# A change to a kernel

A Trainium2 kernel in Tile for eight cores. Each change is traced through the code before it is run; then its result is given, and at the end why.

## The inputs

From the reference program:

~~~python
kernel_name = 'mk_adaln_d1_jaxref_r8_50773b'
~~~

The reference program's inputs, by name, type and shape, before any split over the cores:

~~~text
L0_attn_hidden_states: bfloat16 [8, 512, 128]
L0_attn_in_proj_w: bfloat16 [128, 512]
L0_attn_conv_w: bfloat16 [256, 4]
L0_attn_conv_b: bfloat16 [256]
L0_attn_x_proj_w: bfloat16 [256, 96]
L0_attn_dt_proj_w: bfloat16 [64, 256]
L0_attn_dt_proj_b: bfloat16 [256]
L0_attn_dt_ln_w: bfloat16 [64]
L0_attn_b_ln_w: bfloat16 [16]
L0_attn_c_ln_w: bfloat16 [16]
L0_attn_A_log: bfloat16 [256, 16]
L0_attn_D_skip: bfloat16 [256]
L0_attn_out_proj_w: bfloat16 [256, 128]
L0_attn_input_ln_w: bfloat16 [128]
L0_attn_pre_moe_ln_w: bfloat16 [128]
L0_attn_gate_w: bfloat16 [128, 512]
L0_attn_up_w: bfloat16 [128, 512]
L0_attn_down_w: bfloat16 [512, 128]
L0_ffn_router_w: bfloat16 [160, 128]
L0_ffn_expert_bias: bfloat16 [160]
L0_ffn_w_gate: bfloat16 [160, 64, 128]
L0_ffn_w_down: bfloat16 [160, 128, 64]
L0_ffn_w_gate_shared: bfloat16 [64, 128]
L0_ffn_w_down_shared: bfloat16 [128, 64]
L0_c: bfloat16 [8, 128]
L0_wmod: bfloat16 [128, 768]
~~~

## The kernel

This version passes the check below. Parts that the changes do not touch are left out, as marked.

~~~python
import concourse.tile as tile
from concourse import mybir, bass
from concourse.masks import make_identity
F32 = mybir.dt.float32
BF = mybir.dt.bfloat16
ALU = mybir.AluOpType
AF = mybir.ActivationFunctionType
AX = mybir.AxisListType
ET = mybir.EngineType
CHUNKS = [256, 128, 128]
S = 512
NT = S // 128
NST = 16
NQ = 80
WK, NPB, NACC, NH1, NHS, NCMB = 4, 2, 2, 7, 5, 8
BS, BP, BM = [15.0, 7.5, 0.0], [32.0, 26.0, 20.0], [-14, -17, -20]
def input_shard_spec():
    ax = ("core_a", "core_b", "hbm")
    return {
        "L0_attn_hidden_states": (ax, None, None),
        "L0_c": (ax, None),
        "L0_ffn_w_gate": (ax, None, None),
        "L0_ffn_w_down": (ax, None, None),
    }
class Ring:
    def __init__(self, slots):
        self.slots = slots
        self.free = [(0.0, i) for i in range(len(slots))]
class Buf:
    def __init__(self, ring=None, view=None, t=None):
        self.ring, self.view, self.t = ring, view, t
        self.writers, self.readers, self.users = [], [], 0
        self.slot, self.end = None, 0.0
class Op:
    pass
SAME = {"PE": 0.0, "DVE": 0.08, "ACT": 0.15, "POOL": 0.1, "SP": 0.0}
class Sched:
    def __init__(self):
        self.ops = []
    def op(self, engs, fn, r=(), w=(), wd=(), lat=0.18, ts=None, after=(), bias=0.0, name=""):
        o = Op()
        o.engs, o.fn, o.lat, o.ts, o.bias, o.name = engs, fn, lat, ts, bias, name
        o.bufs = []
        for b in (*r, *w, *wd):
            if b not in o.bufs:
                o.bufs.append(b)
        deps = list(after)
        for b in r:
            deps += b.writers
        for b in w:
            deps += b.writers + b.readers
        o.deps = []
        for d in deps:
            if d is not None and d not in o.deps:
                o.deps.append(d)
        for b in r:
            b.readers.append(o)
        for b in (*w, *wd):
            b.writers.append(o)
        for b in o.bufs:
            b.users += 1
        o.idx = len(self.ops)
        o.succ, o.start = [], None
        for d in o.deps:
            d.succ.append(o)
        self.ops.append(o)
        return o
    def order(self):
        for o in reversed(self.ops):
            m = min(o.engs.values())
            o.rank = m + max([s.rank + o.lat for s in o.succ], default=0.0)
        for o in self.ops:
            o.rank += o.bias
            o.nd = len(o.deps)
            o.ready = 0.0
        engs = {e: 0.0 for e in ("PE", "DVE", "ACT", "POOL", "SP")}
        avail = {e: [] for e in engs}
        cur = {"ACT": "LE"}
        for o in self.ops:
            if o.nd == 0:
                for e in o.engs:
                    avail[e].append(o)
        out = []
        done = set()
        while len(out) < len(self.ops):
            best = None
            for e, tf in engs.items():
                cand = []
                for o in avail[e]:
                    t = o.ready
                    need = {}
                    for b in o.bufs:
                        if b.ring is not None and b.slot is None:
                            need[id(b.ring)] = (b.ring, need.get(id(b.ring), (None, 0))[1] + 1)
                    ok = True
                    for rg, k in need.values():
                        if len(rg.free) < k:
                            ok = False
                            break
                        t = max(t, sorted(rg.free)[k - 1][0])
                    if ok:
                        cand.append((max(t, tf), o))
                if not cand:
                    continue
                t0 = min(c[0] for c in cand)
                now = [c for c in cand if c[0] <= t0 + 0.02]
                def key(c):
                    o = c[1]
                    k = o.rank
                    if e == "ACT" and o.ts is not None and o.ts != cur["ACT"]:
                        k -= 1.5
                    return k
                t1, o = max(now, key=key)
                if len(o.engs) > 1:
                    alt = [x for x in o.engs if x != e][0]
                    fin = t1 + o.engs[e]
                    back = sum(p.engs[alt] for p in avail[alt] if p is not o and p.rank > o.rank and p.ready <= t1 and len(p.engs) == 1)
                    fa = max(engs[alt], o.ready) + back + o.engs[alt]
                    if fa < fin - 0.3 and engs[alt] <= fin:
                        others = [c for c in now if len(c[1].engs) == 1]
                        if others:
                            t1, o = max(others, key=key)
                        else:
                            t1 = max(t1, fa - o.engs[e] + 0.3)
                if best is None or t1 < best[0]:
                    best = (t1, e, o)
            if best is None:
                raise RuntimeError("no step can be placed: " + str([(p.name or p.fn.__qualname__.split(".")[-1] + str(p.fn.__code__.co_firstlineno), sorted(str(len(b.ring.slots)) for b in p.bufs if b.ring and b.slot is None)) for v in avail.values() for p in v][:60]))
            t, e, o = best
            c = o.engs[e]
            if e == "ACT" and o.ts is not None and o.ts != cur["ACT"]:
                c += 1.3
                cur["ACT"] = o.ts
            for b in o.bufs:
                if b.ring is not None and b.slot is None:
                    b.ring.free.sort()
                    b.slot = b.ring.free.pop(0)[1]
            o.start, o.end, o.eng = t, t + c, e
            engs[e] = t + c
            for x in o.engs:
                avail[x].remove(o)
            for b in o.bufs:
                b.users -= 1
                b.end = max(b.end, o.end + 0.1)
                if b.users == 0 and b.ring is not None:
                    b.ring.free.append((b.end, b.slot))
            for s in o.succ:
                s.nd -= 1
                l = SAME[e] if (e in s.engs and len(s.engs) == 1 and o.lat < 1.0) else o.lat
                s.ready = max(s.ready, o.end + l)
                if s.nd == 0:
                    for x in s.engs:
                        avail[x].append(s)
            out.append(o)
        self.makespan = max(engs.values())
        return out
    def issue(self, setter):
        cur = "LE"
        for o in self.order():
            if o.eng == "ACT" and o.ts is not None and o.ts != cur:
                setter(o.ts)
                cur = o.ts
            for b in o.bufs:
                if b.t is None:
                    b.t = b.view(b.ring.slots[b.slot])
            o.fn(o.eng)
def ca(n):
    return 0.06 + 0.00084 * n
def c2(n):
    return 0.06 + 0.00054 * n
def c1(n):
    return 0.07 + 0.00104 * n
def cp(n):
    return 0.08 + 0.0020 * n
def mm(n, k=1):
    return k * max(0.066, 0.00043 * n)
def kernel(tc, ins, outs):
    nc = tc.nc
    V, A, G, P = nc.vector, nc.scalar, nc.gpsimd, nc.tensor
    g = lambda k: ins["L0_attn_" + k][:]
    f = lambda k: ins["L0_ffn_" + k][:]
    ALL = [list(range(8))]
    NCH = len(CHUNKS)
    off = [sum(CHUNKS[:c]) for c in range(NCH)]
    blk = [o // 128 for o in off]
    TM = max(CHUNKS)
    E = {"DVE": V, "POOL": G, "ACT": A}
    with (
        tc.sbuf_pool(name="w", bufs=1) as wp,
        tc.psum_pool(name="ps", bufs=1) as pp,
        tc.tile_pool(name="dr", bufs=1, space=bass.MemoryType.DRAM) as dp,
    ):
        s = Sched()
        op = s.op
        def sb(name, shape, dt=BF):
            return Buf(t=wp.tile(shape, dt, name=name)[:])
        def ring(name, n, nbytes):
            return Ring([wp.tile([128, nbytes // 2], BF, name=f"{name}{i}")[:] for i in range(n)])
        def psring(name, n):
            return Ring([pp.tile([128, 512], F32, name=f"{name}{i}")[:] for i in range(n)])
        wk_r, pb_r, acc_r = psring("wk", WK), psring("pb", NPB), psring("acc", NACC)
# ... lines 202 to 207 left out
        def vw(shape, dt=BF):
            n = 1
            for x in shape[1:]:
                n *= x
            def go(a):
                if dt == BF and a.dtype != BF:
                    a = a.bitcast(BF)
                elif dt == F32 and a.dtype != F32:
                    a = a.bitcast(F32)
                a = a[0:shape[0], 0:n]
                if len(shape) == 3:
                    a = a.rearrange("p (a b) -> p a b", a=shape[1])
                elif len(shape) == 4:
                    a = a.rearrange("p (a b c) -> p a b c", a=shape[1], b=shape[2])
                return a
            return go
        def rb(rg, shape, dt=BF):
            return Buf(rg, vw(shape, dt))
# ... lines 226 to 229 left out
        A.preload_act_table_set("natural_log_exp_and_others")
        def load(b, src, nb=0, part=None, q="SP", lat=2.2):
            def go(e):
                eng = {"SP": nc.sync, "ACT": A, "POOL": G}[q]
                t = b.t if part is None else part(b.t)
                eng.dma_start(out=t, in_=src)
            return op({q: max(0.72, nb / 3.3e5)}, go, wd=[b], lat=lat, name="load")
        X = sb("X", [128, NT, 128])
# ... lines 238 to 251 left out
        load(econv, g("conv_w").rearrange("(o d) k -> o d k", o=1).to_broadcast([128, 256, 4]), 262144,
             part=lambda t: t[:, 0:1024].rearrange("p (o k) -> p o k", k=4))
        def vbc(name, src, n):
            b = sb(name, [128, n])
            load(b, src.rearrange("(o n) -> o n", o=1).to_broadcast([128, n]))
            return b
        def vec2(name, src):
            b = sb(name, [128, 2])
            load(b, src.rearrange("(a p) -> p a", p=128))
            return b
# ... lines 262 to 296 left out
        wdsn = sb("wdsn", [128, 64])
        load(wdsn, f("w_down_shared"))
        ident = wp.tile([128, 128], BF, name="ident")
        make_identity(nc, ident[:])
        identf = wp.tile([128, 128], F32, name="identf")
        G.tensor_copy(identf[:], ident[:])
        def const(name, v, n=1, dt=F32, p=128):
            t = wp.tile([p, n], dt, name=name)
            V.memset(t[:], v)
            return t
        eps5 = const("eps5", 1e-5)
        eps6 = const("eps6", 1e-6)
        mhalf = const("mhalf", -0.5, 4)
        ones1 = const("ones1", 1.0, 128, BF, 1)
        h2T = sb("h2T", [128, 3 + S])
        V.memset(h2T.t[:, 0:3], 0.0)
        zs = sb("zs", [128, 2, S])
        warm = zs.t[:, 0, :]
        V.memset(warm, 0.0)
        es = sb("es", [128, 1], F32)
        op({"ACT": .2}, lambda e: A.activation(es.t, ccol.t, AF.Exp, scale=-1.0), r=[ccol], w=[es], ts="LE")
        Am = sb("Am", [128, 2, NST], F32)
        op({"ACT": .2}, lambda e: A.activation(Am.t, alog.t, AF.Exp), r=[alog], w=[Am], ts="LE")
        bs = sb("bs", [128, NT, 6], F32)
        mv = sb("mv", [128, NT, 2], F32)
        def bn(e):
            for j in range(NT):
                V.bn_stats(bs.t[:, j, :], X.t[:, j, :])
            for j in range(NT):
                V.bn_aggr(mv.t[:, j, :], bs.t[:, j, :])
        op({"DVE": 1.2}, bn, r=[X], w=[mv])
        r1 = sb("r1", [128, NT], F32)
        lt = sb("lt", [128, 16], F32)
        def rstd(out, src, eps, n, view=None):
            def go(e):
                i_ = view(src.t) if view else src.t
                A.activation(out.t, i_, AF.Ln, bias=eps[:])
                A.activation(out.t, out.t, AF.Exp, scale=-0.5)
            return op({"ACT": .42}, go, r=[src], w=[out], ts="LE")
        rstd(r1, mv, eps5, NT, lambda t: t[:, :, 1])
        sc = sb("sc", [128, 1])
        scb = sb("scb", [128, 128])
        def scf(e):
            V.tensor_scalar(es.t, es.t, 1.0, None, op0=ALU.add)
            V.reciprocal(es.t, es.t)
            V.tensor_tensor(sc.t, es.t, ccol.t, op=ALU.mult)
            V.tensor_copy(scb.t, sc.t.to_broadcast([128, 128]))
        op({"DVE": .7}, scf, r=[ccol], w=[es, sc, scb])
        op({"DVE": .1}, lambda e: V.tensor_scalar(Am.t, Am.t, -1.0, None, op0=ALU.mult), w=[Am])
        mtok = rb(wk_r, [128, 512], F32)
        def modmm(e):
            P.matmul(mtok.t[:, 0:384], scb.t, wmod.t[:, 0:384], start=True, stop=True)
            for i in range(3):
                P.matmul(mtok.t[:, 384 + i:385 + i], wmod.t[:, 384 + 128 * i:512 + 128 * i], sc.t, start=True, stop=True)
        modop = op({"PE": .6}, modmm, r=[scb, sc, wmod], w=[mtok])
        wps = rb(wk_r, [128, 512], F32)
        def warmup(e):
            for _ in range(10):
                P.matmul(wps.t, ident[:], warm, start=True, stop=True)
# ... lines 356 to 360 left out
                def adf(e, q=q, b=b, n4=n4):
                    G.affine_select(b.t[:, n4:n4 + 4, :], Am.t[:, q, n4:n4 + 4].unsqueeze(2).to_broadcast([128, 4, 128]),
                                    pattern=[[0, 4], [-1, 128]], compare_op=ALU.is_equal, fill=0.0, base=0, channel_multiplier=1)
# ... lines 364 to 369 left out
        op({"DVE": .2}, lambda e: V.tensor_scalar(mod1.t, mtok.t[:, 128:256], 1.0, None, op0=ALU.add), r=[mtok], w=[mod1])
        op({"ACT": .17}, lambda e: A.copy(mod0.t, mtok.t[:, 0:128]), r=[mtok], w=[mod0])
        def cpm(e):
            A.copy(mod2.t, mtok.t[:, 256:384])
            A.copy(m3f.t, mtok.t[:, 384:387])
# ... lines 375 to 380 left out
            def x1f(e, c=c):
                for j in (2 * c, 2 * c + 1):
                    V.tensor_scalar(xn.t[:, j, :], X.t[:, j, :], mv.t[:, j, 0:1], r1.t[:, j:j + 1], op0=ALU.subtract, op1=ALU.mult)
# ... lines 384 to 386 left out
            def x2f(e, c=c):
                sl = slice(2 * c, 2 * c + 2)
                V.tensor_tensor(xn.t[:, sl, :], xn.t[:, sl, :], mod1.t.unsqueeze(1).to_broadcast([128, 2, 128]), op=ALU.mult)
                V.tensor_tensor(hh.t[:, sl, :], xn.t[:, sl, :], mod0.t.unsqueeze(1).to_broadcast([128, 2, 128]), op=ALU.add)
            op({"DVE": .78}, x2f, r=[xn, mod1, mod0], wd=[hh, hp])
            def sqf(e, c=c):
                for j in (2 * c, 2 * c + 1):
                    A.activation(jk.t, hh.t[:, j, :], AF.Square, scale=128 ** -0.5, accum_out=ms.t[:, j:j + 1])
            op({"ACT": .45}, sqf, r=[hp], wd=[ms])
        r2 = sb("r2", [128, NT], F32)
        r2op = rstd(r2, ms, eps6, NT)
        lnf = sb("lnf", [128, 1], F32)
        op({"DVE": .07, "POOL": .12}, lambda e: E[e].tensor_copy(lnf.t, lnw.t), r=[lnw], w=[lnf])
        for k in range(4):
            def wkf(e, k=k):
                cw_ = econv.t[:, 0:1024].rearrange("p (o k) -> p o k", k=4)
                E[e].scalar_tensor_tensor(econv.t[:, 1024 + 256 * k:1280 + 256 * k], inw.t[:, 0:256], lnf.t, cw_[:, :, k], op0=ALU.mult, op1=ALU.mult)
            op({"DVE": .34}, wkf, r=[inw, lnf], wd=[econv], after=[econv.writers[0]])
        inz = sb("inz", [128, 256])
        op({"DVE": .2, "POOL": .6}, lambda e: E[e].tensor_scalar(inz.t, inw.t[:, 256:512], lnf.t, None, op0=ALU.mult), r=[inw, lnf], w=[inz])
        h2 = rb(h1_r, [128, NT, 128])
        for j in range(NT):
            def h2f(e, j=j):
                if e == "DVE":
                    V.tensor_scalar(h2.t[:, j, :], hh.t[:, j, :], r2.t[:, j:j + 1], None, op0=ALU.mult)
                else:
                    A.activation(h2.t[:, j, :], hh.t[:, j, :], AF.Copy, scale=r2.t[:, j:j + 1])
            op({"DVE": .19, "ACT": .25}, h2f, r=[hh, r2], wd=[h2])
        pth = rb(wk_r, [128, NT, 128])
        def h2t(e):
            for j in range(NT):
                P.transpose(pth.t[:, j, :], h2.t[:, j, :], ident[:])
        op({"PE": .4}, h2t, r=[h2], w=[pth])
        for c in range(NCH):
            def h2e(e, c=c):
                o, nb_ = 3 + off[c], CHUNKS[c] // 128
                V.tensor_copy(h2T.t[:, o:o + CHUNKS[c]].rearrange("h (p j) -> h j p", j=nb_), pth.t[:, blk[c]:blk[c] + nb_, :])
            op({"DVE": .33}, h2e, r=[pth], wd=[h2T])
        convbf = sb("convbf", [128, 2], F32)
        op({"DVE": .07}, lambda e: V.tensor_copy(convbf.t, convb.t), r=[convb], w=[convbf])
        xcb = sb("xc", [128, 2, S])
        xcs = [Buf(t=xcb.t), Buf(t=xcb.t)]
        zops = []
        for d in range(2):
            yc = rb(wk_r, [128, S], F32)
            def ycf(e, d=d, yc=yc):
                for k in range(4):
                    P.matmul(yc.t, econv.t[:, 1024 + 256 * k + 128 * d:1152 + 256 * k + 128 * d], h2T.t[:, k:k + S], start=(k == 0), stop=(k == 3))
            op({"PE": 1.0}, ycf, r=[econv, h2T], w=[yc])
            zops.append(op({"ACT": .5}, lambda e, d=d, yc=yc: A.activation(xcb.t[:, d, :], yc.t, AF.Silu, bias=convbf.t[:, d:d + 1]),
                           r=[yc, convbf], w=[xcs[d]], ts="SI", after=[r2op]))
        for d in range(2):
            zp = rb(wk_r, [128, S], F32)
            op({"PE": .25}, lambda e, d=d, zp=zp: P.matmul(zp.t, inz.t[:, 128 * d:128 * d + 128], h2T.t[:, 3:3 + S], start=True, stop=True),
               r=[inz, h2T], w=[zp])
            zops.append(op({"ACT": .48}, lambda e, d=d, zp=zp: A.activation(zs.t[:, d, :], zp.t, AF.Silu), r=[zp], wd=[zs], ts="SI", after=[r2op]))
        dtbf = sb("dtbf", [128, 2], F32)
        op({"DVE": .07}, lambda e: V.tensor_copy(dtbf.t, dtb.t), r=[dtb], w=[dtbf])
        dtlnf = sb("dtlnf", [64, 1], F32)
        op({"DVE": .07}, lambda e: V.tensor_copy(dtlnf.t, dtlnw.t), r=[dtlnw], w=[dtlnf])
        dtws = sb("dtws", [64, 256])
        op({"DVE": .2}, lambda e: V.tensor_scalar(dtws.t, dtw.t, dtlnf.t, None, op0=ALU.mult), r=[dtw, dtlnf], w=[dtws])
        bc = sb("bc", [128, 1, NST], F32)
        op({"DVE": .1}, lambda e: V.tensor_tensor(bc.t[:, 0, :], blw.t, clw.t, op=ALU.mult), r=[blw, clw], w=[bc])
        dskf = sb("dskf", [128, 2], F32)
        op({"DVE": .07}, lambda e: V.tensor_copy(dskf.t, dsk.t), r=[dsk], w=[dskf])
        dD = sb("dD", [128, 2, 128])
        for d in range(2):
            op({"DVE": .17, "POOL": .57}, lambda e, d=d: E[e].tensor_scalar(dD.t[:, d, :], ident[:], dskf.t[:, d:d + 1], None, op0=ALU.mult), r=[dskf], wd=[dD])
        def clampg(buf, x, n, bias=0.0):
            sg = sb("sg%d" % n, [128, n], F32)
            ab = sb("ab%d" % n, [128, n], F32)
            def go(e):
                t = x(buf.t)
                G.tensor_scalar(sg.t, t, 0.0, 2.0, op0=ALU.is_ge, op1=ALU.mult)
                G.tensor_scalar(sg.t, sg.t, -1.0, None, op0=ALU.add)
                G.tensor_tensor(ab.t, sg.t, t, op=ALU.mult)
                G.tensor_scalar(ab.t, ab.t, 0.25, None, op0=ALU.max)
                G.tensor_tensor(t, ab.t, sg.t, op=ALU.mult)
            op({"POOL": 2.4 if n > 1 else 1.0}, go, w=[buf])
        clampg(mod2, lambda t: t, 128)
        clampg(m3f, lambda t: t[:, 2:3], 1)
        op({"POOL": .2}, lambda e: G.tensor_scalar(m3f.t[:, 1:2], m3f.t[:, 1:2], 1.0, None, op0=ALU.add), w=[m3f])
        pjp = rb(wk_r, [128, NT, 96], F32)
        for d in range(2):
            pass
        def pjf(e):
            for j in range(NT):
                for d in range(2):
                    P.matmul(pjp.t[:, j, :], xcb.t[:, d, 128 * j:128 * j + 128], xpw.t[:, d, :], start=(d == 0), stop=(d == 1))
        op({"PE": .4}, pjf, r=[xpw, xcs[0], xcs[1]], w=[pjp])
        pj = rb(h1_r, [128, NT, 96], F32)
        op({"DVE": .47}, lambda e: V.tensor_copy(pj.t, pjp.t), r=[pjp], w=[pj])
        sq = rb(h1_r, [128, NT, 96], F32)
        m3 = sb("m3", [128, NT, 3], F32)
        def sqm(e):
            V.scalar_tensor_tensor(sq.t[:, :, 0:64], pj.t[:, :, 0:64], 1.0 / 64, pj.t[:, :, 0:64], op0=ALU.mult, op1=ALU.mult)
            V.scalar_tensor_tensor(sq.t[:, :, 64:96], pj.t[:, :, 64:96], 1.0 / 16, pj.t[:, :, 64:96], op0=ALU.mult, op1=ALU.mult)
            V.tensor_reduce(m3.t[:, :, 0:1], sq.t[:, :, 0:64], axis=AX.X, op=ALU.add)
            V.tensor_reduce(m3.t[:, :, 1:3], sq.t[:, :, 64:96].rearrange("p j (g n) -> p j g n", g=2), axis=AX.X, op=ALU.add)
        op({"DVE": 1.1}, sqm, r=[pj], w=[sq, m3])
        r3 = sb("r3", [128, NT, 3], F32)
        def r3f(e):
            A.activation(r3.t, m3.t, AF.Ln, bias=eps6[:])
            A.activation(r3.t, r3.t, AF.Exp, scale=-0.5)
        r3op = op({"ACT": .42}, r3f, r=[m3], w=[r3], ts="LE", after=zops)
        dtn = rb(hs_r, [128, NT, 64])
        Bn = sb("Bn", [128, NT, NST])
        Cb = sb("Cb", [128, NT, NST])
        Cn = sb("Cn", [128, NT, NST], F32)
        op({"DVE": .36}, lambda e: V.tensor_tensor(dtn.t, pj.t[:, :, 0:64], r3.t[:, :, 0:1].to_broadcast([128, NT, 64]), op=ALU.mult), r=[pj, r3], w=[dtn])
        op({"DVE": .15}, lambda e: V.tensor_tensor(Bn.t, pj.t[:, :, 64:80], r3.t[:, :, 1:2].to_broadcast([128, NT, NST]), op=ALU.mult), r=[pj, r3], w=[Bn])
        def cbf(e):
            V.tensor_tensor(Cn.t, pj.t[:, :, 80:96], r3.t[:, :, 2:3].to_broadcast([128, NT, NST]), op=ALU.mult)
            V.tensor_tensor(Cb.t, Cn.t, bc.t.to_broadcast([128, NT, NST]), op=ALU.mult)
        op({"DVE": .35}, cbf, r=[pj, r3, bc], w=[Cn, Cb])
        ptd = rb(wk_r, [64, S])
        def ptdf(e):
            for j in range(NT):
                P.transpose(ptd.t[:, 128 * j:128 * j + 128], dtn.t[:, j, :], ident[:])
        op({"PE": .4}, ptdf, r=[dtn], w=[ptd])
        dtnT = rb(hs_r, [64, S])
        op({"DVE": .33}, lambda e: V.tensor_copy(dtnT.t, ptd.t), r=[ptd], w=[dtnT])
# ... lines 510 to 512 left out
        for d in range(2):
            vp = rb(wk_r, [128, S], F32)
            op({"PE": .25}, lambda e, d=d, vp=vp: P.matmul(vp.t, dtws.t[:, 128 * d:128 * d + 128], dtnT.t, start=True, stop=True), r=[dtws, dtnT], w=[vp])
            spo.append(op({"ACT": .57}, lambda e, d=d, vp=vp: A.activation(dtvb.t[:, d, :], vp.t, AF.Softplus, bias=dtbf.t[:, d:d + 1]),
                          r=[vp, dtbf], w=[dtvs[d]], ts="SP", after=[r3op]))
        bds = []
        for j in range(NT):
            b = rb(cmb_r, [128, NST, 128])
            bds.append([b, [None] * 4])
        for n4 in range(0, NST, 4):
            for j in range(NT):
                b = bds[j][0]
                def bdf(e, j=j, b=b, n4=n4):
                    G.affine_select(b.t[:, n4:n4 + 4, :], Bn.t[:, j, n4:n4 + 4].unsqueeze(2).to_broadcast([128, 4, 128]),
                                    pattern=[[0, 4], [-1, 128]], compare_op=ALU.is_equal, fill=0.0, base=0, channel_multiplier=1)
# ... lines 528 to 532 left out
            op({"DVE": .34}, lambda e, d=d, dtx=dtx: V.tensor_tensor(dtx.t, dtvb.t[:, d, :], xcb.t[:, d, :], op=ALU.mult), r=[dtvs[d], xcs[d]], w=[dtx])
            ptx = rb(wk_r, [128, NT, 128])
            def ptxf(e, d=d, dtx=dtx, ptx=ptx):
                for j in range(NT):
                    P.transpose(ptx.t[:, j, :], dtx.t[:, 128 * j:128 * j + 128], ident[:])
            op({"PE": .4}, ptxf, r=[dtx], w=[ptx])
            b = Buf(t=dtxT.t)
            op({"DVE": .33}, lambda e, d=d, ptx=ptx: V.tensor_copy(dtxT.t[:, d], ptx.t), r=[ptx], w=[b])
            dtxTs.append(b)
        ptc_ = rb(wk_r, [NST, S])
        def ptcf(e):
            for j in range(NT):
                P.transpose(ptc_.t[:, 128 * j:128 * j + 128], Cb.t[:, j, :], ident[:])
        op({"PE": .4}, ptcf, r=[Cb], w=[ptc_])
        cT = rb(tmp_r, [NST, S])
        op({"DVE": .33}, lambda e: V.tensor_copy(cT.t, ptc_.t), r=[ptc_], w=[cT])
        cdt = dp.tile([NST, S], BF, name="cd")
# ... lines 550 to 552 left out
        for c in range(NCH):
            T = CHUNKS[c]
# ... lines 555 to 561 left out
        dA = {}
        dops = []
        for d in range(2):
            for n in range(NST):
                ps = rb(wk_r, [128, S], F32)
                op({"PE": .25}, lambda e, d=d, n=n, ps=ps: P.matmul(ps.t, ad[d].t[:, n, :], dtvb.t[:, d, :], start=True, stop=True),
                   r=[ad[d], dtvs[d]], w=[ps])
                if n % 2 == 0:
                    b = rb(h1_r, [128, 2, S])
                one = Buf(t=0)
                dops.append(op({"ACT": .478}, lambda e, b=b, ps=ps, n=n: A.activation(b.t[:, n % 2, :], ps.t, AF.Exp), r=[ps], wd=[one], ts="LE", after=spo))
                dops[-1].bufs.append(b)
                b.users += 1
                dA[d, n] = (one, b)
        mine = rb(cmb_r, [128, 20, 128])
        for b in range(5):
            pt = rb(wk_r, [128, 4, 128])
            def sh1(e, b=b, pt=pt):
                for i in range(4):
                    k = 4 * b + i
                    src = wgn(eraw.t)[:, k, :] if k < 10 else wdn(eraw.t)[:, 2 * (k - 10):2 * (k - 10) + 2, :].rearrange("h e i -> h (e i)")
                    P.transpose(pt.t[:, i, :], src, ident[:])
            op({"PE": .4}, sh1, r=[eraw], w=[pt], after=[r3op], bias=-25.0)
            def sh2(e, b=b, pt=pt):
                if e == "DVE":
                    V.tensor_copy(mine.t[:, 4 * b:4 * b + 4, :], pt.t)
                else:
                    A.copy(mine.t[:, 4 * b:4 * b + 4, :], pt.t)
            op({"DVE": .34}, sh2, r=[pt], wd=[mine], bias=-25.0)
        coll = tc.collective(replica_groups=ALL, shared_outs=[wall.t] + [x.t for x in evs], sems=1 + NCH)
        cc = coll.__enter__()
        def gather(e):
            cc.remote_dma_broadcast_einops(
                wall.t.rearrange("p r k h -> p r (k h)"), mine.t.rearrange("p k h -> p (k h)"),
                remote_sem=cc.sems[0], repeat="R p f -> S p R f")
            cc.wait_inc(cc.sems[0], 16, acquire=[wall.t])
        gop = op({"POOL": 1.2}, gather, r=[mine], w=[wall], lat=16.0, after=[b.writers[0] for b in cbc.values()])
        pre = sb("pre", [1, 1], F32)
        siop = op({"ACT": .06}, lambda e: A.copy(pre.t, eps5[0:1, :]), ts="SI", after=dops, bias=40.0)
        pt2 = rb(wk_r, [128, 512])
        def pt2f(e):
            P.transpose(pt2.t[:, 0:128], rwn.t[:, 0, :], ident[:])
            P.transpose(pt2.t[:, 128:160], rwn.t[0:32, 1, :], ident[0:32, 0:32])
            P.transpose(pt2.t[:, 160:224], wgsn.t, ident[0:64, 0:64])
            P.transpose(pt2.t[0:64, 256:384], wdsn.t, ident[:])
        op({"PE": .3}, pt2f, r=[rwn, wgsn, wdsn], w=[pt2])
        rwT = sb("rwT", [128, 160], F32)
        wgsT = sb("wgsT", [128, 64])
        wdsT = sb("wdsT", [64, 128])
        def pt2e(e):
            A.copy(rwT.t, pt2.t[:, 0:160])
            A.copy(wgsT.t, pt2.t[:, 160:224])
            A.copy(wdsT.t, pt2.t[0:64, 256:384])
        op({"ACT": .5}, pt2e, r=[pt2], w=[rwT, wgsT, wdsT])
        pmf = sb("pmf", [128, 1], F32)
        op({"DVE": .07, "POOL": .12}, lambda e: E[e].tensor_copy(pmf.t, pmw.t), r=[pmw], w=[pmf], bias=-15.0)
        for wt in (gw, uw):
            op({"DVE": .2, "POOL": 1.1}, lambda e, wt=wt: E[e].tensor_scalar(wt.t, wt.t, pmf.t, None, op0=ALU.mult), r=[pmf], w=[wt], bias=-15.0)
        dng = sb("dng", [128, 4, 128])
        op({"DVE": .6}, lambda e: V.tensor_tensor(dng.t, dnw.t, mod2.t.unsqueeze(1).to_broadcast([128, 4, 128]), op=ALU.mult), r=[dnw, mod2], w=[dng], bias=-15.0)
        car = {(d, n): sb(f"car{d}_{n}", [128, 4, 1]) for d in range(2) for n in range(0, NST, 4)}
        yzs, pbq = [], [None] * NPB
        def scan_chunk(c):
            T, B = CHUNKS[c], BS[c]
            NB, SPB = T // 128, 512 // T
            yp = rb(acc_r, [128, 2, T], F32)
            yz = sb(f"yz{c}", [128, 2, T])
            for d in range(2):
                for n4 in range(0, NST, 4):
                    h = rb(hs_r, [128, 4, T])
                    for n0 in range(n4, n4 + 4, SPB):
                        pb = rb(pb_r, [128, SPB, T], F32)
                        def pbf(e, d=d, n0=n0, pb=pb):
                            for i in range(SPB):
                                for j in range(NB):
                                    P.matmul(pb.t[:, i, 128 * j:128 * j + 128], dtxT.t[:, d, blk[c] + j, :], bds[blk[c] + j][0].t[:, n0 + i, :], start=True, stop=True)
                        op({"PE": mm(128, SPB * NB)}, pbf, r=[dtxTs[d]] + [Buf(t=0)], w=[pb],
                           after=[bds[blk[c] + j][1][n4 // 4] for j in range(NB)] + pbq[-NPB:][:1], bias=B)
                        for j in range(NB):
                            bds[blk[c] + j][0].users += 1
                            s.ops[-1].bufs.append(bds[blk[c] + j][0])
                        for i in range(SPB):
                            def scf_(e, n=n0 + i, i=i, pb=pb, h=h, d=d, n4=n4):
                                init = 0.0 if c == 0 else car[d, n4].t[:, n - n4, :]
                                V.tensor_tensor_scan(h.t[:, n - n4, :], dA[d, n][1].t[:, n % 2, off[c]:off[c] + T], pb.t[:, i, :], initial=init, op0=ALU.mult, op1=ALU.add)
                            op({"DVE": .165 + T * .00164}, scf_, r=[dA[d, n0 + i][0], pb] + ([car[d, n4]] if c else []), wd=[h], bias=B, name=f"scan{c}")
                            s.ops[-1].bufs.append(dA[d, n0 + i][1])
                            dA[d, n0 + i][1].users += 1
                        pbq.append(s.ops[-1])
                    if c < NCH - 1:
                        op({"POOL": .13, "ACT": .12}, lambda e, h=h, d=d, n4=n4: (G.tensor_copy if e == "POOL" else A.copy)(car[d, n4].t, h.t[:, :, T - 1:T]), r=[h], w=[car[d, n4]], bias=B)
                    prevs = s.ops[-1:]
                    for n0 in range(n4, n4 + 4, SPB):
                        def hcf(e, h=h, d=d, n0=n0, n4=n4):
                            k = n0 - n4
                            E[e].tensor_tensor(h.t[:, k:k + SPB, :], h.t[:, k:k + SPB, :], cbc[c, n4].t[:, n0:n0 + SPB, :], op=ALU.mult)
                        o = op({"POOL": cp(512), "DVE": c2(512)}, hcf, r=[cbc[c, n4], h], bias=B, name=f"hc{c}")
                        if c < NCH - 1:
                            o.deps.append(car[d, n4].writers[-1]); car[d, n4].writers[-1].succ.append(o)
                        def ysf(e, h=h, d=d, n0=n0, n4=n4):
                            for n in range(n0, n0 + SPB):
                                P.matmul(yp.t[:, d, :], ident[:], h.t[:, n - n4, :], start=(n == 0), stop=False)
                            if n0 == NST - SPB:
                                P.matmul(yp.t[:, d, :], dD.t[:, d, :], xcb.t[:, d, off[c]:off[c] + T], start=False, stop=True)
                        o = op({"PE": mm(T, SPB)}, ysf, r=[dD, xcs[d]], w=[yp], bias=B, after=[o])
                        o.bufs.append(h)
                        h.users += 1
                op({"DVE": .35}, lambda e, d=d: V.tensor_tensor(yz.t[:, d, :], yp.t[:, d, :], zs.t[:, d, off[c]:off[c] + T], op=ALU.mult),
                   r=[yp, zs], wd=[yz], bias=B)
            yzs.append(yz)
        st = [dict() for _ in range(NCH)]
        def prstd(out, src, eps, view, n, B):
            t = sb(out.nm + "p", [128, n], F32)
            def go(e):
                G.tensor_scalar(t.t, view(src.t), eps, None, op0=ALU.add)
                G.tensor_tensor(out.t, t.t, mhalf[:, 0:n], op=ALU.pow)
            op({"POOL": .4 + .2 * n}, go, r=[src], w=[out], bias=B)
        def post(c):
            T, B = CHUNKS[c], BP[c]
            NB = T // 128
            bsl = slice(blk[c], blk[c] + NB)
            S_ = st[c]
            yz = yzs[c]
            mp = rb(wk_r, [128, NB, 128], F32)
            def mpf(e):
                v = yz.t.rearrange("d a (p j) -> d a j p", j=NB)
                for j in range(NB):
                    for d in range(2):
                        P.matmul(mp.t[:, j, :], v[:, d, j, :], opw.t[:, d, :], start=(d == 0), stop=(d == 1))
            op({"PE": mm(128, 2 * NB)}, mpf, r=[yz, opw], w=[mp], bias=B)
            hid = rb(tmp_r, [128, NB, 128], F32)
            op({"DVE": c1(T)}, lambda e: V.tensor_tensor(hid.t, mp.t, hh.t[:, bsl, :], op=ALU.add), r=[mp, hh], w=[hid], bias=B)
            m = sb(f"ms4{c}", [128, NB], F32)
            def msf(e):
                for j in range(NB):
                    V.tensor_tensor_reduce(out=jk.t, in0=hid.t[:, j, :], in1=hid.t[:, j, :], op0=ALU.mult, op1=ALU.add,
                                           scale=1.0 / 128, scalar=0.0, accum_out=m.t[:, j:j + 1])
            op({"DVE": .35 * NB}, msf, r=[hid], w=[m, jk], bias=B)
            r4 = sb(f"r4{c}", [128, NB], F32)
            r4.nm = f"r4{c}"
            prstd(r4, m, 1e-6, lambda t: t, NB, B)
            hn = rb(tmp_r, [128, NB, 128])
            for j in range(NB):
                def hnf(e, j=j):
                    if e == "DVE":
                        V.tensor_scalar(hn.t[:, j, :], hid.t[:, j, :], r4.t[:, j:j + 1], None, op0=ALU.mult)
                    else:
                        A.activation(hn.t[:, j, :], hid.t[:, j, :], AF.Copy, scale=r4.t[:, j:j + 1])
                op({"DVE": .19, "ACT": .25}, hnf, r=[hid, r4], wd=[hn], bias=B)
            ptn = rb(wk_r, [128, T])
            def ptnf(e):
                for j in range(NB):
                    P.transpose(ptn.t[:, 128 * j:128 * j + 128], hn.t[:, j, :], ident[:])
            op({"PE": .1 * NB}, ptnf, r=[hn], w=[ptn], bias=B)
            hnT = rb(tmp_r, [128, T])
            op({"DVE": .07 + .0007 * T, "ACT": ca(T)}, lambda e: (V.tensor_copy if e == "DVE" else A.copy)(hnT.t, ptn.t), r=[ptn], w=[hnT], bias=B)
            ffh = rb(ff_r, [128, 4, T])
            for k2 in range(2):
                gp = rb(wk_r, [128, 2, T], F32)
                up = rb(wk_r, [128, 2, T], F32)
                def gpf(e, k2=k2, gp=gp, w_=gw):
                    for i in range(2):
                        k = 2 * k2 + i
                        P.matmul(gp.t[:, i, :], w_.t[:, 128 * k:128 * k + 128], hnT.t, start=True, stop=True)
                op({"PE": mm(T, 2)}, gpf, r=[gw, hnT], w=[gp], bias=B)
                op({"PE": mm(T, 2)}, lambda e, k2=k2, up=up, gpf=gpf: gpf(e, k2, up, uw), r=[uw, hnT], w=[up], bias=B)
                sg = rb(tmp_r, [128, 2, T])
                op({"ACT": ca(2 * T)}, lambda e, sg=sg, gp=gp: A.activation(sg.t, gp.t, AF.Silu), r=[gp], w=[sg], ts="SI", after=[siop], bias=B)
                op({"DVE": c1(2 * T)}, lambda e, k2=k2, sg=sg, up=up: V.tensor_tensor(ffh.t[:, 2 * k2:2 * k2 + 2, :], up.t, sg.t, op=ALU.mult),
                   r=[up, sg], wd=[ffh], bias=B)
            fpp = rb(wk_r, [128, NB, 128], F32)
            def fpf(e):
                for j in range(NB):
                    for k in range(4):
                        P.matmul(fpp.t[:, j, :], ffh.t[:, k, 128 * j:128 * j + 128], dng.t[:, k, :], start=(k == 0), stop=(k == 3))
            op({"PE": mm(128, 4 * NB)}, fpf, r=[ffh, dng], w=[fpp], bias=B)
            at = rb(tmp_r, [128, NB, 128], F32)
            S_["x1"] = x1 = sb(f"x1{c}", [128, NB, 128], F32)
            def x0f(e):
                E[e].tensor_tensor(at.t, hid.t, mod2.t.unsqueeze(1).to_broadcast([128, NB, 128]), op=ALU.mult)
                E[e].tensor_tensor(at.t, at.t, X.t[:, bsl, :], op=ALU.add)
            op({"POOL": 2 * cp(T) + .1, "DVE": 2 * c1(T) + .1}, x0f, r=[hid, mod2, X], w=[at], bias=B)
            op({"DVE": c1(T)}, lambda e: V.tensor_tensor(x1.t, fpp.t, at.t, op=ALU.add), r=[fpp, at], w=[x1], bias=B)
            m2 = sb(f"mv2{c}", [128, NB, 2], F32)
            b2 = sb(f"b2{c}", [128, NB, 6], F32)
            def bnf(e):
                for j in range(NB):
                    V.bn_stats(b2.t[:, j, :], x1.t[:, j, :])
                for j in range(NB):
                    V.bn_aggr(m2.t[:, j, :], b2.t[:, j, :])
            op({"DVE": .3 * NB + .1}, bnf, r=[x1], w=[m2, b2], bias=B)
            r5 = sb(f"r5{c}", [128, NB], F32)
            r5.nm = f"r5{c}"
            prstd(r5, m2, 1e-5, lambda t: t[:, :, 1], NB, B)
            xn2 = rb(tmp_r, [128, NB, 128], F32)
            for j in range(NB):
                op({"DVE": .27, "POOL": .58}, lambda e, j=j: E[e].tensor_scalar(xn2.t[:, j, :], x1.t[:, j, :], m2.t[:, j, 0:1], r5.t[:, j:j + 1],
                                                                                op0=ALU.subtract, op1=ALU.mult), r=[x1, m2, r5], wd=[xn2], bias=B)
            pt3 = rb(wk_r, [128, T], F32)
            def pt3f(e):
                for j in range(NB):
                    P.transpose(pt3.t[:, 128 * j:128 * j + 128], xn2.t[:, j, :], identf[:])
            op({"PE": .25 * NB}, pt3f, r=[xn2], w=[pt3], bias=B)
            h3f = rb(tmp_r, [128, T], F32)
            S_["h3T"] = h3T = sb(f"h3T{c}", [128, T])
            op({"DVE": c1(T), "ACT": ca(T) + .1}, lambda e: V.tensor_scalar(h3f.t, pt3.t, m3f.t[:, 1:2], m3f.t[:, 0:1], op0=ALU.mult, op1=ALU.add) if e == "DVE"
               else A.activation(h3f.t, pt3.t, AF.Identity, scale=m3f.t[:, 1:2], bias=m3f.t[:, 0:1]), r=[pt3, m3f], w=[h3f], bias=B)
            op({"ACT": ca(T) + .2}, lambda e: A.activation(h3T.t, pt3.t, AF.Identity, scale=m3f.t[:, 1:2], bias=m3f.t[:, 0:1]),
               r=[pt3, m3f], w=[h3T], bias=B)
            lp = rb(wk_r, [128, NB, 160], F32)
            def lpf(e):
                for j in range(NB):
                    P.matmul(lp.t[:, j, :], ones1[:], ebias.t, start=True, stop=False)
                    P.matmul(lp.t[:, j, :], h3f.t[:, 128 * j:128 * j + 128], rwT.t, start=False, stop=True)
            op({"PE": .5 * NB}, lpf, r=[h3f, rwT, ebias], w=[lp], bias=B)
            pr = rb(tmp2_r, [128, NB, 160], F32)
            op({"ACT": ca(160 * NB)}, lambda e: A.activation(pr.t, lp.t, AF.Tanh, scale=0.5), r=[lp], w=[pr], ts="SI", after=[siop], bias=B)
            m8 = sb(f"m8{c}", [128, NB, 8], F32)
            rep = rb(tmp2_r, [128, NB, 160], F32)
# ... lines 781 to 783 left out
            def topk(e):
                for j in range(NB):
                    V.max(m8.t[:, j, :], pr.t[:, j, :])
                for j in range(NB):
                    V.match_replace(out=rep.t[:, j, :], in_to_replace=m8.t[:, j, :], in_values=pr.t[:, j, :], imm_value=-1.0)
            op({"DVE": .5 * NB}, topk, r=[pr], w=[m8, rep], bias=B)
            op({"POOL": .1 + .33 * NB, "DVE": .06 + .17 * NB}, lambda e: E[e].tensor_tensor(sel.t, pr.t, rep.t, op=ALU.subtract), r=[pr, rep], w=[sel], bias=B)
            def sums(e):
                V.tensor_scalar(m8.t, m8.t, 1.0, None, op0=ALU.add)
                V.tensor_reduce(sm.t, m8.t, axis=AX.X, op=ALU.add)
                V.tensor_scalar(sm.t, sm.t, 2e-9, 0.4, op0=ALU.add, op1=ALU.mult)
                V.reciprocal(sm.t, sm.t)
            op({"DVE": .5}, sums, w=[m8, sm], bias=B)
            for j in range(NB):
                def cbf_(e, j=j):
                    if e == "DVE":
                        V.tensor_scalar(cb.t[:, j, :], sel.t[:, j, :], sm.t[:, j, :], None, op0=ALU.mult)
                    else:
                        A.activation(cb.t[:, j, :], sel.t[:, j, :], AF.Copy, scale=sm.t[:, j, :])
                op({"DVE": .21, "ACT": .28}, cbf_, r=[sel, sm], wd=[cb], bias=B)
            ptk = rb(wk_r, [128, 2, T])
            def ptkf(e):
                for j in range(NB):
                    P.transpose(ptk.t[:, 0, 128 * j:128 * j + 128], cb.t[:, j, 0:128], ident[:])
                    P.transpose(ptk.t[0:32, 1, 128 * j:128 * j + 128], cb.t[:, j, 128:160], ident[:])
            op({"PE": .2 * NB}, ptkf, r=[cb], w=[ptk], bias=B)
            ct = rb(tmp_r, [128, 2, T])
            cdb = Buf(t=dp.tile([2, NQ, T], BF, name=f"cmbd{c}")[:])
            for q in range(2):
                pn = 128 if q == 0 else 32
                def cte(e, q=q, pn=pn):
                    (V.tensor_copy if e == "DVE" else A.copy)(ct.t[0:pn, q, :], ptk.t[0:pn, q, :])
# ... lines 816 to 826 left out
                def cmbf(e, q=q, k=k, cmb=cmb):
                    cv = cdb.t[:, q:q + k, :].rearrange("two q t -> two (q t)")
                    nc.sync.dma_start(out=cmb.t.rearrange("p q t -> p (q t)"), in_=cv.unsqueeze(1).to_broadcast([2, 64, k * T]))
# ... lines 830 to 834 left out
        def moe(c):
            gprev[0] = gprev[1]
            T, B = CHUNKS[c], BM[c]
            NB = T // 128
            S_ = st[c]
# ... lines 840 to 846 left out
            ZP = 512 // T
            q0 = 0
            while q0 < NQ:
                GP = min(4 if q0 == 0 else 1024 // T, NQ - q0)
# ... lines 851 to 853 left out
                    def gate(e, q0=q0, z0=z0, z=z):
                        for i in range(ZP):
                            q = q0 + z0 + i
                            P.matmul(z.t[:, i, :], wall.t[:, q // 10, q % 10, :], h3T.t, start=True, stop=True)
# ... lines 858 to 871 left out
                def mult(e, h1=h1, pieces=pieces):
                    for i, n, cm, o in pieces:
                        E[e].tensor_tensor(h1.t[:, i:i + n, :], h1.t[:, i:i + n, :], cm.t[:, o:o + n, :], op=ALU.mult)
                op({"DVE": c2(GP * T), "POOL": cp(GP * T)}, mult, r=[p_[2] for p_ in pieces], w=[h1], bias=B, name=f"mult{c}")
                def down(e, q0=q0, h1=h1, GP=GP):
                    for i in range(GP):
                        q = q0 + i
                        P.matmul(acc.t, wall.t[:, q // 10, 10 + q % 10, :], h1.t[:, i, :], start=False, stop=(q == NQ - 1))
# ... lines 880 to 884 left out
            def ptof(e):
                for j in range(NB):
                    P.transpose(pto.t[:, j, :], mo.t[:, 128 * j:128 * j + 128], ident[:])
            op({"PE": .1 * NB}, ptof, r=[mo], w=[pto], bias=B)
            ob = sb(f"ob{c}", [128, NB, 128])
            op({"DVE": c1(T)}, lambda e: V.tensor_tensor(ob.t, pto.t, x1.t, op=ALU.add), r=[pto, x1], w=[ob], bias=B)
            def send(e):
                cc.remote_dma_broadcast_einops(evs[c].t.rearrange("p r j h -> p r (j h)"), ob.t.rearrange("p j h -> p (j h)"),
                                               remote_sem=cc.sems[1 + c], repeat="R p f -> S p R f")
                cc.wait_inc(cc.sems[1 + c], 16, acquire=[evs[c].t])
# ... lines 895 to 904 left out
        SETS = {"LE": "natural_log_exp_and_others", "SI": "silu_and_others"}
        def setter(ts):
            if ts in SETS:
                A.preload_act_table_set(SETS[ts])
            else:
                A.preload_act_table({"SP": AF.Softplus, "SG": AF.Sigmoid}[ts])
# ... lines 911 to 914 left out
~~~

## The check

Each version is built for the chip and then run in the instruction-level simulator with its race detector on. The run must end, and the outputs must be finite and agree with the reference within bounds. A version can fail by a data race, a semaphore race, a deadlock, NaN or inf, wrong values, a read of memory that it has not written, or a refusal by the build. The simulator fills memory that was never written with NaN and refuses most reads of bytes that still belong to an earlier tile. Tile gives a tile its slot at its first write; tiles of one tag take their slots in the order in which the code first writes them, while other ready work may be reordered; a deadlock over slots is found when the kernel is built.

## Change 1, to the kernel above

~~~diff
--- before.py
+++ after.py
@@ -69,8 +69,10 @@
         for o in reversed(self.ops):
             m = min(o.engs.values())
             o.rank = m + max([s.rank + o.lat for s in o.succ], default=0.0)
+        for o in reversed(self.ops):
+            o.rank = max([o.rank + (o.bias if o.bias < 18 else 0)] + [x.rank + 0.01 for x in o.succ])
         for o in self.ops:
-            o.rank += o.bias
+            o.rank += o.bias if o.bias >= 18 else 0
             o.nd = len(o.deps)
             o.ready = 0.0
         engs = {e: 0.0 for e in ("PE", "DVE", "ACT", "POOL", "SP")}
@@ -306,7 +308,6 @@
             return t
         eps5 = const("eps5", 1e-5)
         eps6 = const("eps6", 1e-6)
-        mhalf = const("mhalf", -0.5, 4)
         ones1 = const("ones1", 1.0, 128, BF, 1)
         h2T = sb("h2T", [128, 3 + S])
         V.memset(h2T.t[:, 0:3], 0.0)
@@ -671,11 +672,9 @@
             yzs.append(yz)
         st = [dict() for _ in range(NCH)]
         def prstd(out, src, eps, view, n, B):
-            t = sb(out.nm + "p", [128, n], F32)
             def go(e):
-                G.tensor_scalar(t.t, view(src.t), eps, None, op0=ALU.add)
-                G.tensor_tensor(out.t, t.t, mhalf[:, 0:n], op=ALU.pow)
-            op({"POOL": .4 + .2 * n}, go, r=[src], w=[out], bias=B)
+                G.tensor_scalar(out.t, view(src.t), eps, -0.5, op0=ALU.add, op1=ALU.pow)
+            op({"POOL": .4 + .1 * n}, go, r=[src], w=[out], bias=B)
         def post(c):
             T, B = CHUNKS[c], BP[c]
             NB = T // 128
~~~

### Trace

1. The hunks, in order.
   - `Sched.order`: a second reversed pass sets `o.rank = max([o.rank + bias if bias < 18], succ.rank + 0.01)`. The later loop adds only biases of 18 or more. It touches issue order, and through it the ring slots of `wk_r`, `h1_r`, `hs_r`, `cmb_r`, `tmp_r` and `acc_r`.
   - `mhalf` [128,4] F32 is removed.
   - `prstd`: tile `r4{c}p`/`r5{c}p` is removed, and two Pool instructions become one `tensor_scalar` (add eps, pow -0.5). The cost changes to .4+.1n.

2. The rank pass itself. Every edge made by `op` runs from an earlier op to a later one. The manual edge `o.deps.append(car[d, n4].writers[-1])` also points from an older op to the newer `o`, with the matching `succ.append(o)`. Reversed iteration therefore meets each successor before its predecessor, and `x.rank` is already final. Ops with no successor give a one-element list, so `max` is defined. `o.nd` is still `len(o.deps)`. Closed.

3. Which ranks move. Scans of chunk 0 have bias 15, so producers such as `dtx`, `bdf` and the `dA` exps rise to at least scan rank + 0.01. Chunk 1 gives 7.5 and chunk 2 gives 0. `post` biases are 32, 26 and 20, all at least 18, so they are still added last. `siop` (40) is the same. `sh1`/`sh2` (-25) lead to the gather with bias 0, so they now sit just above the gather rank instead of 25 below. `dng` (-15) rises to just above `fpf`.

4. Can a new order put a reader ahead of its writer? The dependency lists do not depend on rank: an op enters `avail` only at `nd == 0`.
   - `pbf` carries a dummy `Buf(t=0)`, but its real order comes from `after=[bds[...][1][n4 // 4]...]`; the lines that fill these entries are left out.
   - Scans read `dA[d,n][1]` with `r=[dA[d, n0 + i][0]...]`, whose writer is the exp.
   - `ysf` has `after=[o]`, the multiply on `h`.
   - `hcf` overwrites `h` in place, and the added `car` edge keeps the carry copy first for c=0 and c=1. For c=2 there is no carry.
   Closed for the printed lines.

5. Does a ring slot pass to a new user early? A slot returns only when `b.users == 0`, after all users are emitted. The manual additions raise both `bufs` and `users`. Example: a `dA` pair has 2 exp users plus 2 scans in each of 3 chunks, 8 in all. `users` is fully counted before `order()` runs. Ring slots are whole tiles, so the framework sees the overwrite after the old reads in issue order and places the waits. Closed.

6. PSUM groups. For c=0, `yp` is [128,2,256] F32, exactly 2 KiB, so d=1's `start` clears bits in d=0's bank. `ysf` has `w=[yp]`, so every d=0 step and the d=0 `yz` read precede the first d=1 step whatever the rank. The d=0 sum is complete by then. The Trainium skill's PSUM page says clearing touches bits, not data. Closed.

7. Could greedy placement get stuck over slots? `sh1` rises and takes `wk_r` slots, but each `pt` is released by one `sh2`. `mine` takes one of 8 `cmb_r` slots beside four `bds`; that is 5, and the gather frees it. `gprev` and some `cmb_r` users are left out. Inside `post`, every bias is added as before and successor reductions never lower an op's own path rank, so relative order there is close to the old one. `acc_r` has two slots: an early moe accumulator delays a later `yp` but does not need it. The `h1_r` size against 16 live pairs rests on left-out ring lines, which the passing version satisfies with the same lifetimes. No cycle shows, though full placement cannot be replayed here; this stays the residual risk.

8. Collectives on Pool. The gather and sends block on `cc.sems[0]` and `cc.sems[1 + c]`, one semaphore per transfer. All eight cores issue the same order, and no send needs a peer's later step. Closed.

9. The new `prstd`. For r4, input `m.t` and output are [128,NB] F32. For r5, the input is `t[:, :, 1]`, stride 2, also [128,NB]. All are in SBUF, so Pool may touch them. The arithmetic is (x+eps)^-0.5, identical to before, with x a mean square or variance, so the base is positive. Pow already ran on Pool as `tensor_tensor`; the Trainium skill does not say whether the `tensor_scalar` form differs. Two-op immediate `tensor_scalar` on Pool already appears in `clampg`. The removed tile and `mhalf` have no other printed reader. The in-Pool dependency between two instructions disappears with the pair.

10. Weighing. No certain fault was found. The riskiest new access is the Pool `tensor_scalar` with pow reading `m2`, whose bytes are ordered by `r=[src]` after `bnf` with `w=[m2, b2]`. The remaining doubts are a stuck slot placement under the new ranks and a builder rule on pow. The forecast is that the version passes.

Verdict before the run: it passes the check (chance of passing: 80 in 100).

### Result

The version was refused by the build.

~~~text
AssertionError: tensor_scalar on nc.gpsimd: op0=add and op1=pow must each be one of bypass, add, subtract, mult, max, min, is_equal, is_gt, is_ge, is_le, is_lt, the Pool engine's TENSOR_SCALAR op set (neuron-cc: NCC_IXCG966 "Instruction engine check failed (Pool)"; a bit-vector op pair is a Vector-engine-only form there, NCC_IBIR766). not_equal and the bit-vector ops run on nc.vector.tensor_scalar; divide, pow, mod and abs_max on neither engine's tensor_scalar
~~~

## Trying a fix

The message refuses a `tensor_scalar` on `nc.gpsimd` with op0=add and op1=pow: the Pool list holds add but not pow, and pow is on neither engine's `tensor_scalar`. The only printed call with that pair is `G.tensor_scalar(out.t, view(src.t), eps, -0.5, op0=ALU.add, op1=ALU.pow)` in `prstd`, reached for r4 and r5 of each chunk. The change set it off by folding the old `tensor_tensor` pow into the add. Step 9 took the two forms as alike; step 10 left the rule as a doubt. The repair supplies the exponent as a tensor: `mhalf` returns and Pool's `tensor_tensor` takes the power, the form that the passing version ran. Moving the call to `V` would not help. The sum can sit in `out.t`, so the extra tile stays removed. The other printed Pool `tensor_scalar` calls use add, subtract, mult, max or is_ge only.

~~~diff
--- before.py
+++ after.py
@@ -309,4 +309,5 @@
         eps5 = const("eps5", 1e-5)
         eps6 = const("eps6", 1e-6)
+        mhalf = const("mhalf", -0.5, 4)
         ones1 = const("ones1", 1.0, 128, BF, 1)
         h2T = sb("h2T", [128, 3 + S])
@@ -674,5 +675,6 @@
         def prstd(out, src, eps, view, n, B):
             def go(e):
-                G.tensor_scalar(out.t, view(src.t), eps, -0.5, op0=ALU.add, op1=ALU.pow)
+                G.tensor_scalar(out.t, view(src.t), eps, None, op0=ALU.add)
+                G.tensor_tensor(out.t, out.t, mhalf[:, 0:n], op=ALU.pow)
             op({"POOL": .4 + .1 * n}, go, r=[src], w=[out], bias=B)
         def post(c):
~~~

Both Pool instructions use forms that the passing version built. The second reads and rewrites `out.t` at the same elements, and Tile orders it after the add; readers of r4 and r5 come after both. `mhalf` has 4 columns and n is at most 2. `issue` runs `order()` to its end before any `fn`, so placement under the new ranks already succeeded, and the unchanged cost keeps that order. A hidden fault in left-out lines that the new order exposes is the remaining risk. Chance of passing: 86 in 100.

The patched version passed the check.

The pass confirms the legal Pool pow and the new ranks together under the check; the patched version was not run on a chip. The patch cures the fault for the check. It gives up the fold into one instruction and the removal of `mhalf`, but keeps the scratch tile out and the rank change in. The cost `.4 + .1 * n` now stands for two instructions. Neither half was run alone.

## Why change 1 failed

The rule that decides the case comes from the build: a Pool `tensor_scalar` may use only ops of its own set, in either position, and pow is not among them. Before the change, the sum and the power were separate instructions. The sum was a legal `tensor_scalar`, and `G.tensor_tensor(out.t, t.t, mhalf[:, 0:n], op=ALU.pow)` took the exponent from a tensor, which the build accepts.

On a chip. The build refuses this version, so no program exists and nothing reaches a chip.

The trace in hindsight. Step 9 went wrong. It noted that pow already ran on Pool as `tensor_tensor`, and then let the `tensor_scalar` calls in `clampg` stand as support. That precedent shows only the two-op shape: those calls use `is_ge`, `mult`, `add` and `max`. The kernel gave a warning sign: the old code kept a four-column constant `mhalf` solely to feed pow as a tensor operand, a detour that an immediate exponent would have spared. Step 10 named a builder rule on pow as a doubt but still ranked the pass above it.

Step 7 left slot placement as the residual risk. `issue` completes `order()` before it calls any `fn`, so the placement had already ended when the refusal came, and the patched version kept the same costs and passed.

Two other statements are false on reading alone. Step 3 says that `dng` rises to just above `fpf`. The second pass does that, but the last loop then adds the `post` bias of 32, 26 or 20 to `fpf` and nothing to `dng`, so `dng` ends below the `fpf` that lifted it. Step 8 says that the gather and sends block on their semaphores. By default `cc.wait_inc` executes nothing and holds no engine; this core's later accesses to the buffers in `acquire=` wait for the count. Neither error bears on the refusal.

To carry over. When a change writes or alters a `tensor_scalar` on Pool, check each of its two ops against the op set of that instruction form, also where the op already runs on Pool as a `tensor_tensor`. Another call of the same form with other ops proves nothing about pow.
